# A change to a kernel

A Trainium2 kernel in raw Bass for eight cores. Each change is traced through the code before it is run; then its result is given, and at the end why.

## The inputs

From the reference program:

~~~python
kernel_name = 'mk_seq_preln_d1_jaxref_4096_63f434'
def setup_inputs(seed: int = 0):
    np.random.seed(seed)
    _w = jnp.asarray
    def _L0_attn_setup():
        import jax, jax.numpy as jnp
        import numpy as np
        HIDDEN = 4096
        NHQ = 32
        NHKV = 8
        HEAD_DIM = HIDDEN // NHQ
        THETA = 10000.0
        def _rope(x, theta_base):
            b, h, s, d = x.shape
            inv_freq = 1.0 / theta_base ** (jnp.arange(0, d, 2, dtype=jnp.float32)[:d // 2] / d)
            freqs = jnp.arange(s, dtype=jnp.float32)[:, None] * inv_freq[None, :]
            cos = jnp.cos(freqs).astype(x.dtype)
            sin = jnp.sin(freqs).astype(x.dtype)
            x1, x2 = (x[..., :d // 2], x[..., d // 2:])
            return jnp.concatenate([x1 * cos - x2 * sin, x2 * cos + x1 * sin], axis=-1)
        key = jax.random.key(seed)
        ks = jax.random.split(key, 5)
        std = 1.0 / np.sqrt(HIDDEN)
        x = jax.random.normal(ks[0], (2, 2048, HIDDEN), dtype=jnp.float32)
        Wq = jax.random.normal(ks[1], (HIDDEN, HIDDEN), dtype=jnp.float32) * std
        Wk = jax.random.normal(ks[2], (HIDDEN, NHKV * HEAD_DIM), dtype=jnp.float32) * std
        Wv = jax.random.normal(ks[3], (HIDDEN, NHKV * HEAD_DIM), dtype=jnp.float32) * std
        Wo = jax.random.normal(ks[4], (HIDDEN, HIDDEN), dtype=jnp.float32) * std
        return {'x': x, 'Wq': Wq, 'Wk': Wk, 'Wv': Wv, 'Wo': Wo}
    _L0_attn_in = _L0_attn_setup()
    def _L0_ffn_setup():
        import jax, jax.numpy as jnp
        import numpy as np
        LORA_R = 16
        SCALE = 16.0 / np.sqrt(16.0)
        NUM_EXPERTS = 4
        TOP_K = 2
        IN_F = 4096
        OUT_F = 4096
        key = jax.random.key(seed)
        k_x, k_a, k_b, k_r = jax.random.split(key, 4)
        x = jax.random.normal(k_x, (2, 2048, IN_F), dtype=jnp.float32)
        A = jax.random.normal(k_a, (NUM_EXPERTS, LORA_R, IN_F), dtype=jnp.float32) * (1.0 / np.sqrt(IN_F))
        B = jax.random.normal(k_b, (NUM_EXPERTS, OUT_F, LORA_R), dtype=jnp.float32) * 0.02
        Wr = jax.random.normal(k_r, (NUM_EXPERTS, IN_F), dtype=jnp.float32) * 0.02
        return {'x': x, 'A': A, 'B': B, 'Wr': Wr}
    _L0_ffn_in = _L0_ffn_setup()
    _d = {
        "L0_attn_x": _L0_attn_in["x"],
        "L0_attn_Wq": _L0_attn_in["Wq"],
        "L0_attn_Wk": _L0_attn_in["Wk"],
        "L0_attn_Wv": _L0_attn_in["Wv"],
        "L0_attn_Wo": _L0_attn_in["Wo"],
        "L0_ffn_A": _L0_ffn_in["A"],
        "L0_ffn_B": _L0_ffn_in["B"],
        "L0_ffn_Wr": _L0_ffn_in["Wr"],
    }
    _x0 = _d["L0_attn_x"]
    _d["L0_attn_x"] = jax.random.normal(jax.random.fold_in(jax.random.key(seed), 1), (8, 2048, 4096), dtype=_x0.dtype)
    del _x0
    return _d
~~~

## The kernel

This version passes the check below. Parts that the changes do not touch are left out, as marked.

~~~python
import numpy as np
import ml_dtypes
import concourse.bass as bass
import concourse.mybir as mybir
from concourse.bass_utils import run_bass_kernel_spmd
BFNP = ml_dtypes.bfloat16
F32 = mybir.dt.float32
F32R = mybir.dt.float32r
BF16 = mybir.dt.bfloat16
AX = mybir.AxisListType.X
OP = mybir.AluOpType
AF = mybir.ActivationFunctionType
NEG_SHIFT = -16.0
EPS = 1e-5
D = 4096
S = 2048
NCH = D // 128
NKV = 8
NG = 4
NT = S // 128
NE = 4
R = 16
ER = NE * R
EW = ER + NE + 1
SCL = float(1.0 / np.sqrt(128.0))
GQ = (1, 2, 3, 0)
TILES = tuple(4 * g + jl for g in range(NG) for jl in (3, 2, 1, 0))
STEPS = [(tp, j, i) for tp, j in enumerate(TILES) for i in range(j + 1)]
NSTEP = len(STEPS)
ENDS = [sum(j + 1 for j in TILES[:tp + 1]) - 1 for tp in range(NT)]
ONES_AT = {ENDS[tp] + 3: tp for tp in range(NT)}
OUT_AT = {ENDS[tp] + 5: tp for tp in range(NT)}
NTICK = NSTEP + 5
def stage_units(k):
    q = [(k, "Q", h, g) for h in range(4) for g in GQ]
    if k == 0:
        return [(k, c, 0, g) for g in range(NG) for c in "KV"] + q
    return q + [(k, c, 0, g) for c in "KV" for g in range(NG)]
UNITS = [u for k in range(NKV) for u in stage_units(k)]
NU = len(UNITS)
UNIT_NO = {u: n for n, u in enumerate(UNITS)}
ROPED = [u for u in UNITS if u[1] != "V"]
ROPE_NO = {u: n for n, u in enumerate(ROPED)}
HEADS = []
# ... lines 45 to 47 left out
HEAD_NO = {hd: n for n, hd in enumerate(HEADS)}
FIRST_UNIT = {hd: min(n for n, u in enumerate(UNITS) if u[:3] == hd) for hd in HEADS}
FINAL_UNIT = {hd: max(n for n, u in enumerate(UNITS) if u[:3] == hd) for hd in HEADS}
NBLK = 4 * len(HEADS)
def ropes_ready(k, g):
    need = [(k, "K", 0, gg) for gg in range(g + 1)] + [(k, "Q", h, g) for h in range(4)]
    return max(ROPE_NO[u] for u in need) + 1
def adds_of(tp):
    return max(1, TILES[tp])
ADDS_THROUGH = [sum(adds_of(t) for t in range(tp + 1)) for tp in range(NT)]
ADDS_STAGE = ADDS_THROUGH[-1]
def adds_at(step):
    k, s = divmod(step, NSTEP)
    tp, j, i = STEPS[s]
    before = ADDS_THROUGH[tp] - adds_of(tp)
    return k * ADDS_STAGE + before + max(1, i)
def blk_slot(b):
    return b if b < 8 else (b - 8) % 7
def blk_fill(b):
    return sum(1 for x in range(b + 1) if blk_slot(x) == blk_slot(b))
def unit_ticks(n):
    k, pos = divmod(n, 24)
    if n < 24 or (n < NU and pos >= 16):
        return 0, 0, 0
    if n < NU:
        return k - 1, NTICK * pos // 16, NTICK * (pos + 1) // 16
    u = n - NU
    first = 0 if u == 0 else min(NTICK, 16 + 5 * (u - 1))
    return 7, first, min(NTICK, 16 + 5 * u)
def by_dve(n):
    return 2 + n % 2
def evacs_dve(n):
    return sum(by_dve(m) for m in range(n))
def evacs_act(n):
    return 4 * n - evacs_dve(n)
NH = 39
NW = 3
NOUT = 8
NPU = NG * 32
def deltas_in(u):
    g, j = divmod(u, 32)
    if g == 0 or j < 2 or j > 10:
        return range(0)
    a = 0 if j == 2 else 2 + 4 * (j - 3)
    return range((g - 1) * 32 + a, (g - 1) * 32 + min(32, 2 + 4 * (j - 2)))
def build_program():
    nc = bass.Bass("TRN2", target_bir_lowering=False)
    x_d = nc.dram_tensor("x", [S, D], F32, kind="ExternalInput").ap()
    xt_d = nc.dram_tensor("xt", [NG, 32, 128, 512], F32, kind="ExternalInput").ap()
    wqkv_d = nc.dram_tensor("wqkv", [NKV, 6, 128, D], F32, kind="ExternalInput").ap()
    wo_d = nc.dram_tensor("wo", [32, 128, D], F32, kind="ExternalInput").ap()
    awr_d = nc.dram_tensor("awr", [128, NCH * EW], F32, kind="ExternalInput").ap()
    bcat_d = nc.dram_tensor("bcat", [128, D // 2], F32, kind="ExternalInput").ap()
    cost_d = nc.dram_tensor("cost", [128, S], F32, kind="ExternalInput").ap()
    sint_d = nc.dram_tensor("sint", [128, S], F32, kind="ExternalInput").ap()
    iden_d = nc.dram_tensor("iden", [128, 128], BF16, kind="ExternalInput").ap()
    idenf_d = nc.dram_tensor("idenf", [EW, EW], F32, kind="ExternalInput").ap()
    tri_d = nc.dram_tensor("tri", [128, 128], BF16, kind="ExternalInput").ap()
    out_d = nc.dram_tensor("out", [NG, 32, 128, 512], F32, kind="ExternalOutput").ap()
    wos_d = nc.dram_tensor("wos", [32, 128, D], BF16, kind="Internal").ap()
    ao_d = nc.dram_tensor("aod", [NG, 128, 28 * 512], BF16, kind="Internal").ap()
    backing_h = nc.sbuf_tensor("backing", [128, 212800], mybir.dt.uint8).__enter__()
    base_addr = nc.lookup_mloc(backing_h).addr
    def at(name, cols, dtype, off):
        size = 2 if dtype == BF16 else 4
        assert off + cols * size <= 212800 and off % 4 == 0
        return nc.alloc_sbuf_tensor_at(name, [128, cols], dtype, offset=base_addr + off)
    XQ = 131072
    EO = XQ + 28672
    KO = EO + 4096
    TO = KO + 8192
    WR = TO + 16384
    ES = WR + 14336
    RC = ES + 4096
    TT = RC + 2048
    CO = TT + 2048
# ... lines 124 to 154 left out
    cvals = small[:, 12:16]
    onec = small[:, 16:17]
    aoT = [at("aoT0", 28 * 512, BF16, 0), at("aoT1", 28 * 512, BF16, 3 * 32768)]
    h_off = ([28672, 30720] + [32768 + 2048 * i for i in range(16)]
# ... lines 159 to 164 left out
    AQ = XQ + 4096
    awr = at("awr_sb", NCH * EW, BF16, AQ)
    shift = at("shift", 512, F32, AQ + 4416)
    ssq = at("ssq", 512, F32, AQ + 4416 + 2048)
    sq = at("sq", 512, F32, AQ + 4416 + 4096)
    dring = [at("d0", 512, BF16, AQ + 4416 + 6144), at("d1", 512, BF16, TT), at("d2", 512, BF16, TT + 1024)]
    csum = at("csum", EW, F32, AQ + 4416 + 7168)
    idenf = at("idenf_sb", EW, F32, AQ + 4416 + 7168 + 288)
    bcat = at("bcat_sb", D // 2, BF16, EO)
    midsb = at("midsb", 512, F32, KO)
    gcm = at("gcm", 272, F32, KO + 2048)
    gtmp = at("gtmp", 272, F32, KO + 3136)
    gmidT = at("gmidT", 512, BF16, KO + 4224)
    gmid = at("gmid", 256, BF16, KO + 5248)
    gsm = at("gsm", 128, F32, KO + 5760)
    bank = [nc.psum_tensor(f"bank{i}", [128, 512], F32).__enter__()[:, :] for i in range(8)]
    pbank, sbank, obank = bank[0:2], bank[2:4], bank[4:6]
    nbank, mbank = bank[6], bank[7]
    lnbank = [b.bitcast(BF16) for b in bank[2:6]]
    mbank_bf = mbank.bitcast(BF16)
    dbank = bank[2:6]
    def sem(name):
        return nc.semaphore(name).__enter__()
    s_iden, s_tri, s_cos, s_sin, s_idf = (sem("iden_in"), sem("tri_in"), sem("cos_in"),
                                          sem("sin_in"), sem("idenf_in"))
    s_awr, s_bcat = sem("awr_in"), sem("bcat_in")
    s_x = [sem(f"x{i}_in") for i in range(4)]
    s_w = [sem(f"w{i}_in") for i in range(8)]
# ... lines 193 to 196 left out
    s_xl = [sem(f"xt{i}_in") for i in range(NOUT)]
    s_out = [sem(f"out{i}_done") for i in range(NOUT)]
    s_cv, s_bn, s_ag, s_nm = sem("consts"), sem("bnstats"), sem("bnaggr"), sem("nmean_done")
    s_ln1, s_rs, s_xn = sem("lnvar"), sem("negmr_done"), sem("normed")
    s_tp, s_evd, s_eva = sem("tile_transposed"), sem("xnT_by_dve"), sem("xnT_by_act")
    s_prj, s_blk = sem("unit_done"), sem("block_used")
    s_rr, s_rope = sem("rope_products"), sem("rope_done")
    s_vT, s_vtp, s_ve = sem("vT_evac"), sem("v_transposed"), sem("v_evac")
    s_sc, s_ex, s_tri_v, s_pv, s_es = (sem("scores_done"), sem("exp_done"), sem("tri_done"),
                                       sem("pv_done"), sem("rowsum_add"))
    s_n, s_ln, s_rcp, s_ao = sem("rowsum_bcast"), sem("rowsum_ln"), sem("rowsum_rcp"), sem("ao_done")
    s_wo, s_h, s_hb = sem("wo_unit_done"), sem("resid_done"), sem("h0_cast")
    s_shm, s_sh, s_d = sem("shift_mm"), sem("shift_done"), sem("d_done")
    s_sq, s_ss = sem("square_done"), sem("square_sum")
    s_mid, s_me, s_st, s_cs, s_csd = (sem("mid_mm"), sem("mid_evac"), sem("token_stats"),
                                      sem("colsum_mm"), sem("colsum_evac"))
    s_gv, s_gr, s_gx, s_gt, s_gte = (sem("gate_ops"), sem("rstd2_done"), sem("gate_exp"),
                                     sem("gmidT_mm"), sem("gmidT_evac"))
    s_dl, s_la = sem("delta_mm"), sem("delta_add")
    def qhead(k, g, hh, p0=0, p1=128):
        return qslot[(k % 2, g)][p0:p1, hh * 512:(hh + 1) * 512]
    def qtile(k, g, jl):
        return qslot[(k % 2, g)][:, :].rearrange("p (h t) -> p h t", t=512)[
            :, :, jl * 128:(jl + 1) * 128]
    def heads4(ap):
        return ap.rearrange("p (h q) -> p h q", q=128)
    def xchunk(g, ci):
        return xnT[:, (g * NCH + ci) * 512:(g * NCH + ci + 1) * 512]
    def x_fill(n):
        return (n % 4, n // 4 + 1) if n < 12 else ((n - 12) % 2, 4 + (n - 12) // 2)
    GATE_OPS = 18
    def tensor_program(e):
        def tile_transposes(n, q):
            src = xsn[x_fill(n)[0]]
            e.wait_ge(s_xn, 2 * n + q // 2 + 1)
            if n and q < by_dve(n - 1):
                e.wait_ge(s_evd, evacs_dve(n - 1) + q + 1)
            elif n:
                e.wait_ge(s_eva, evacs_act(n - 1) + q - by_dve(n - 1) + 1)
            for c in range(8):
                m = nc.tensor.transpose(lnbank[q][:, c * 128:(c + 1) * 128],
                                        src[:, (q * 8 + c) * 128:(q * 8 + c + 1) * 128],
                                        iden[:, :])
            m.then_inc(s_tp, 1)
        def score(step):
            k, s = divmod(step, NSTEP)
            tp, j, i = STEPS[s]
            g, jl = divmod(j, 4)
            if tp % 4 == 0 and i == 0:
                e.wait_ge(s_rope, ropes_ready(k, g))
            if step >= 2:
                e.wait_ge(s_ex, step - 1)
            nc.tensor.matmul(heads4(sbank[step % 2]), kt[:, i * 128:(i + 1) * 128],
                             qtile(k, g, jl), start=True, stop=True).then_inc(s_sc, 1)
        def values(step):
            k, s = divmod(step, NSTEP)
# ... lines 253 to 256 left out
            if i == 0 and tp % 4 == 0:
                e.wait_ge(s_ve, k * 4 + j // 4 + 1)
            e.wait_ge(s_ex, step + 1)
            if i == j:
                e.wait_ge(s_tri_v, t + 1)
            nc.tensor.matmul(obank[t % 2], vt[:, i * 128:(i + 1) * 128], ering[step % 4][:, :],
                             start=(i == 0), stop=(i == j)).then_inc(s_pv, 1)
        def row_sums(t):
            k, tp = divmod(t, NT)
            e.wait_ge(s_es, k * ADDS_STAGE + ADDS_THROUGH[tp])
            if t:
                e.wait_ge(s_ln, t)
            nc.tensor.matmul(nbank, onesr[:, :], esum[t % 2][:, :],
                             start=True, stop=True).then_inc(s_n, 1)
        def tick(k, s):
            if s < NSTEP:
                score(k * NSTEP + s)
            if s in ONES_AT:
                row_sums(k * NT + ONES_AT[s])
            if 2 <= s < NSTEP + 2:
                values(k * NSTEP + s - 2)
        def v_transposes(n):
            k, c, hh, g = UNITS[n]
            nv = k * 4 + g
            e.wait_ge(s_vT, nv + 1)
            if nv:
                e.wait_ge(s_ve, nv)
            for a in range(4):
                m = nc.tensor.transpose(mbank_bf[:, a * 128:(a + 1) * 128],
                                        tb[nv % 2][:, a * 128:(a + 1) * 128], iden[:, :])
            m.then_inc(s_vtp, 1)
        def tick_slots(n, span):
            k, a, b = unit_ticks(n)
            at_mm = {}
            for x in range(a, b):
                at_mm.setdefault((2 * (x - a) + 1) * span // (2 * (b - a)), []).append(x)
            return k, at_mm
        def bank_free(n):
            if n < 2:
                return
            u = UNITS[n - 2]
            if u[1] == "V":
                e.wait_ge(s_vT, u[0] * 4 + u[3] + 1)
            else:
                e.wait_ge(s_rr, 3 * (ROPE_NO[u] + 1))
        def delta(d):
            g, j = divmod(d, 32)
            if d % 32 == 0:
                e.wait_ge(s_gte, g + 1)
            if d == 0:
                e.wait_ge(s_bcat, 16)
            if d >= 4:
                e.wait_ge(s_la, d - 3)
            p0 = 64 * (j % 2)
            nc.tensor.matmul(dbank[d % 4], bcat[p0:p0 + 64, (j // 2) * 128:(j // 2 + 1) * 128],
                             gmidT[p0:p0 + 64, :], start=True, stop=True).then_inc(s_dl, 1)
        def mid_product(u):
            g, j = divmod(u, 32)
            e.wait_ge(s_d, u + 1)
            if u == 0:
                e.wait_ge(s_awr, 16)
            nc.tensor.matmul(mbank[0:EW, :], awr[:, j * EW:(j + 1) * EW], dring[u % 3][:, :],
                             start=(j == 0), stop=(j == 31)).then_inc(s_mid, 1)
        def shift_product(g):
            e.wait_ge(s_hb, g + 1)
            if g == 0:
                e.wait_ge(s_ve, 4 * NKV)
            else:
                e.wait_ge(s_me, g)
            nc.tensor.matmul(mbank, onesb[:, :], dring[(g * 32) % 3][:, :],
                             start=True, stop=True).then_inc(s_shm, 1)
        def column_sums():
            e.wait_ge(s_ln, NKV * NT)
            for ci in range(NCH):
                m = nc.tensor.matmul(nbank[:, 0:EW], onesb[:, :], awr[:, ci * EW:(ci + 1) * EW],
                                     start=(ci == 0), stop=(ci == NCH - 1))
            m.then_inc(s_cs, 1)
        def token_stats(g):
            e.wait_ge(s_me, g + 1)
            e.wait_ge(s_ss, 31 * (g + 1))
            if g == 0:
                e.wait_ge(s_csd, 1)
                e.wait_ge(s_idf, 16)
            else:
                e.wait_ge(s_gv, GATE_OPS * g)
            for t in range(4):
                nc.tensor.transpose(nbank[:, t * EW:(t + 1) * EW],
                                    midsb[0:EW, t * 128:(t + 1) * 128], idenf[0:EW, 0:EW])
            for t in range(4):
                m = nc.tensor.matmul(nbank[:, 4 * EW + t:4 * EW + t + 1],
                                     ssq[:, t * 128:(t + 1) * 128], onec[:, 0:1],
                                     start=True, stop=True)
            m.then_inc(s_st, 1)
        def gmid_transposes(g):
            e.wait_ge(s_gv, GATE_OPS * (g + 1))
            if g == 0:
                e.wait_ge(s_ex, NKV * NSTEP)
            else:
                e.wait_ge(s_la, g * 32)
            for p0 in (0, 64):
                for t in range(4):
                    m = nc.tensor.matmul(dbank[3][p0:p0 + 64, t * 128:(t + 1) * 128],
                                         gmid[:, t * 64:(t + 1) * 64], iden[:, :],
                                         start=True, stop=True)
            m.then_inc(s_gt, 1)
        e.wait_ge(s_iden, 16)
# ... lines 363 to 390 left out
        for u in range(NPU):
# ... lines 392 to 401 left out
            for ci in range(NCH):
                if j == 0 and ci == 28:
                    e.wait_ge(s_ao, 7 * NT + 4 * (g + 1))
                src = aoT[g % 2][:, ci * 512:(ci + 1) * 512] if ci < 28 else qhead(7, g, ci - 28)
                m = nc.tensor.matmul(pbank[u % 2], wob[u % NW][:, ci * 128:(ci + 1) * 128], src,
                                     start=(ci == 0), stop=(ci == NCH - 1))
                if ci == NCH - 1:
                    m.then_inc(s_wo, 1)
                for s in at_mm.get(ci, ()):
                    tick(ka, s)
                if u == 0 and ci == 15:
                    v_transposes(NU - 1)
                if ci % 8 == 5 and len(dl) > (ci // 8 - (4 - len(dl))) >= 0:
                    delta(dl[ci // 8 - (4 - len(dl))])
                if ci == 6 and j == 1 and g:
                    token_stats(g - 1)
                if ci == 8 and j == 2:
                    mid_product(u - 2)
                if ci == 12 and j == 2 and g:
                    gmid_transposes(g - 1)
                if ci == 16 and j == 1:
                    shift_product(g)
                if ci == 24 and u and j != 1:
                    mid_product(u - 1)
            if u == 31:
                column_sums()
        mid_product(NPU - 1)
        token_stats(NG - 1)
        gmid_transposes(NG - 1)
        for d in range(96, 128):
            delta(d)
    def scalar_program(e):
        def normalise(n, between):
# ... lines 435 to 443 left out
            e.wait_ge(s_nm, n + 1)
            nc.scalar.activation(negmr[p], nmean[p], AF.Identity, scale=rstd[p]).then_inc(s_rs, 1)
            e.wait_ge(s_rs, n + 1)
            nc.scalar.activation(xsn[b][:, 0:2048], xs[b][:, 0:2048], AF.Identity,
# ... lines 448 to 452 left out
        def evac_xnT(n):
            g, jl = divmod(n, 4)
            for q in range(by_dve(n), 4):
                dst = xnT[:, (g * NCH + q * 8) * 512:(g * NCH + q * 8 + 8) * 512].rearrange(
                    "p (a t) -> p a t", t=512)[:, :, jl * 128:(jl + 1) * 128]
                e.wait_ge(s_tp, 4 * n + q + 1)
                nc.scalar.activation(dst, heads4(lnbank[q]), AF.Identity).then_inc(s_eva, 1)
        def evac_vT(n):
            k, c, hh, g = UNITS[n]
            nv = k * 4 + g
            e.wait_ge(s_prj, n + 1)
            if k == 0:
                e.wait_ge(s_rope, ROPE_NO[(0, "K", 0, g)] + 1)
            else:
                e.wait_ge(s_rope, ROPE_NO[(k, "K", 0, NG - 1)] + 1)
            if nv >= 2:
                e.wait_ge(s_vtp, nv - 1)
            nc.scalar.activation(tb[nv % 2][:, :], pbank[n % 2], AF.Identity).then_inc(s_vT, 1)
        def evac_v(n):
            k, c, hh, g = UNITS[n]
            nv = k * 4 + g
            e.wait_ge(s_vtp, nv + 1)
            if k:
                e.wait_ge(s_pv, k * NSTEP)
            nc.scalar.activation(vt[:, g * 512:(g + 1) * 512], mbank_bf[:, 0:512],
                                 AF.Identity).then_inc(s_ve, 1)
        def exponentials(step):
            e.wait_ge(s_sc, step + 1)
            if step >= 4:
                e.wait_ge(s_pv, step - 3)
                e.wait_ge(s_es, adds_at(step - 4))
            nc.scalar.activation(ering[step % 4][:, :], sbank[step % 2], AF.Exp,
                                 bias=cvals[:, 3:4], scale=cvals[:, 2:3]).then_inc(s_ex, 1)
        def inverse_sums(t):
            e.wait_ge(s_n, t + 1)
            if t:
                e.wait_ge(s_ao, t)
            nc.scalar.activation(rcp[:, :], nbank, AF.Ln).then_inc(s_ln, 1)
            e.wait_ge(s_ln, t + 1)
            nc.scalar.activation(rcp[:, :], rcp[:, :], AF.Exp, scale=-1.0).then_inc(s_rcp, 1)
        def tick(k, s):
            if s < NSTEP:
                exponentials(k * NSTEP + s)
            if s in ONES_AT:
                inverse_sums(k * NT + ONES_AT[s])
        def square(u):
            g, j = divmod(u, 32)
            e.wait_ge(s_d, u + 1)
            if j == 0:
                if g:
                    e.wait_ge(s_st, g)
                else:
                    e.wait_ge(s_aod[1], 16 * 7)
                nc.scalar.activation(ssq[:, :], dring[u % 3][:, :], AF.Square).then_inc(s_sq, 1)
                return
            if 31 * g + j - 1 >= 1:
                e.wait_ge(s_ss, 31 * g + j - 1)
            nc.scalar.activation(sq[:, :], dring[u % 3][:, :], AF.Square).then_inc(s_sq, 1)
        def evac_mid(g):
            e.wait_ge(s_mid, 32 * (g + 1))
            if g:
                e.wait_ge(s_st, g)
            nc.scalar.activation(midsb[0:EW, :], mbank[0:EW, :], AF.Identity).then_inc(s_me, 1)
        def gate_rows(g):
            e.wait_ge(s_gv, GATE_OPS * g + 4)
            nc.scalar.activation(gsm[:, 16:20], gsm[:, 12:16], AF.Ln,
                                 bias=cvals[:, 0:1]).then_inc(s_gr, 1)
            e.wait_ge(s_gr, 2 * g + 1)
            nc.scalar.activation(gsm[:, 20:24], gsm[:, 16:20], AF.Exp,
                                 scale=cvals[:, 1:2]).then_inc(s_gr, 1)
            e.wait_ge(s_gv, GATE_OPS * g + 13)
            nc.scalar.activation(gsm[:, 64:80], gsm[:, 48:64], AF.Exp).then_inc(s_gx, 1)
        def evac_gmidT(g):
            e.wait_ge(s_gt, g + 1)
            if g:
                e.wait_ge(s_dl, 32 * g)
            nc.scalar.activation(gmidT[:, :], dbank[3], AF.Identity).then_inc(s_gte, 1)
        e.wait_ge(s_cv, 8)
        for n in range(NT):
            def between(n=n):
                if n:
                    evac_xnT(n - 1)
# ... lines 535 to 572 left out
            if g and j == 2:
                evac_gmidT(g - 1)
        square(NPU - 1)
        evac_mid(NG - 1)
        gate_rows(NG - 1)
        evac_gmidT(NG - 1)
    def vector_program(e):
        def stats(n):
            p = n % 2
            b, fill = x_fill(n)
            e.wait_ge(s_x[b], 16 * fill)
            if n:
                e.wait_ge(s_ag, n)
            for su in range(8):
                nc.vector.bn_stats(bst[:, 6 * su:6 * (su + 1)],
                                   xs[b][:, 512 * su:512 * (su + 1)]).then_inc(s_bn, 1)
            e.wait_ge(s_bn, 8 * (n + 1))
            if n >= 2:
                e.wait_ge(s_rs, n - 1)
            nc.vector.bn_aggr(agg[p], bst[:, :]).then_inc(s_ag, 1)
            e.wait_ge(s_ag, n + 1)
            nc.vector.tensor_scalar(nmean[p], agg[p][:, 0:1], -1.0, 0.0,
                                    OP.mult, OP.add).then_inc(s_nm, 1)
        def evac_xnT(n, q):
            g, jl = divmod(n, 4)
            dst = xnT[:, (g * NCH + q * 8) * 512:(g * NCH + q * 8 + 8) * 512].rearrange(
                "p (a t) -> p a t", t=512)[:, :, jl * 128:(jl + 1) * 128]
            e.wait_ge(s_tp, 4 * n + q + 1)
            nc.vector.tensor_copy(dst, heads4(lnbank[q])).then_inc(s_evd, 1)
        def rope(n):
# ... lines 603 to 614 left out
            elif (k == 0 and hh == 0 and g == GQ[0]) or (k and c == "Q" and hh == 0 and g == GQ[0]):
                e.wait_ge(s_vtp, 4 * k if k else 4)
            nc.vector.tensor_tensor(tb[0][:, :], p, cost[:, c0:c0 + 512], OP.mult).then_inc(s_rr, 1)
            nc.vector.tensor_tensor(tb[1][0:64, :], p[64:128, :], sint[64:128, c0:c0 + 512],
                                    OP.mult).then_inc(s_rr, 1)
            nc.vector.tensor_tensor(tb[1][64:128, :], p[0:64, :], sint[0:64, c0:c0 + 512],
                                    OP.mult).then_inc(s_rr, 1)
            if c == "K":
                dst = kt[:, c0:c0 + 512]
                if k:
                    e.wait_ge(s_sc, k * NSTEP)
            else:
                dst = qhead(k, g, hh)
# ... lines 628 to 631 left out
            e.wait_ge(s_rr, 3 * (no + 1))
            nc.vector.tensor_tensor(dst, tb[0][:, :], tb[1][:, :], OP.add).then_inc(s_rope, 1)
        def accumulate(step):
            k, s = divmod(step, NSTEP)
            tp, j, i = STEPS[s]
            t = k * NT + tp
            er = ering[step % 4]
            e.wait_ge(s_ex, step + 1)
            if i == j:
                nc.vector.tensor_tensor(heads4(er[:, :]), heads4(er[:, :]),
                                        tri[:, :].unsqueeze(1).broadcast_to([128, 4, 128]),
                                        OP.mult).then_inc(s_tri_v, 1)
                e.wait_ge(s_tri_v, t + 1)
            if i == 0 and j:
# ... lines 646 to 650 left out
            elif i == 1:
                nc.vector.tensor_tensor(esum[t % 2][:, :], ering[(step - 1) % 4][:, :], er[:, :],
                                        OP.add).then_inc(s_es, 1)
            else:
                e.wait_ge(s_es, adds_at(step) - 1)
                nc.vector.tensor_tensor(esum[t % 2][:, :], esumf[t % 2], er[:, :],
                                        OP.add).then_inc(s_es, 1)
        def attention_out(t):
            k, tp = divmod(t, NT)
            g, jl = divmod(TILES[tp], 4)
            e.wait_ge(s_rcp, t + 1)
            e.wait_ge(s_pv, k * NSTEP + ENDS[tp] + 1)
            nc.vector.tensor_tensor(qtile(k, g, jl), heads4(obank[t % 2]), heads4(rcp[:, :]),
                                    OP.mult).then_inc(s_ao, 1)
        def tick(k, s):
            if s in OUT_AT:
                attention_out(k * NT + OUT_AT[s])
            if s < NSTEP:
                accumulate(k * NSTEP + s)
        def residual(u):
            hs = h[u % NH]
            e.wait_ge(s_xl[u % NOUT], 16 * (u // NOUT + 1))
            e.wait_ge(s_wo, u + 1)
            nc.vector.tensor_tensor(hs[:, :], pbank[u % 2], hs[:, :], OP.add).then_inc(s_h, 1)
        def cast_first(g):
            u = g * 32
            e.wait_ge(s_h, u + 1)
            if u >= 3:
                e.wait_ge(s_mid, u - 2)
                e.wait_ge(s_sq, u - 2)
            else:
                e.wait_ge(s_aod[1], 16 * 7)
                e.wait_ge(s_aod[2], 16 * 7)
                e.wait_ge(s_aod[3], 16 * 7)
            nc.vector.tensor_copy(dring[u % 3][:, :], h[u % NH][:, :]).then_inc(s_hb, 1)
        def shift_copy(g):
            e.wait_ge(s_shm, g + 1)
            nc.vector.tensor_copy(shift[:, :], mbank).then_inc(s_sh, 1)
            e.wait_ge(s_sh, g + 1)
        def centre(u):
            e.wait_ge(s_h, u + 1)
            if u >= 3:
                e.wait_ge(s_mid, u - 2)
                e.wait_ge(s_sq, u - 2)
            elif u:
                e.wait_ge(s_vtp, 4 * NKV)
            nc.vector.tensor_tensor(dring[u % 3][:, :], h[u % NH][:, :], shift[:, :],
                                    OP.subtract).then_inc(s_d, 1)
        def gates(g):
            n0 = GATE_OPS * g
            mt = nbank[:, 0:4 * EW].rearrange("p (t v) -> p t v", v=EW)
            cm = gcm[:, :].rearrange("p (t v) -> p t v", v=EW - 1)
            tm = gtmp[:, :].rearrange("p (t v) -> p t v", v=EW - 1)
            lg = cm[:, :, ER:ER + NE]
            sums = [128, 4, EW - 1]
            four = [128, 4, NE]
            def row(c):
                return gsm[:, c:c + 4]
            def row3(c, shape):
                return row(c).unsqueeze(2).broadcast_to(shape)
            def grid(c):
                return gsm[:, c:c + 16].rearrange("p (t v) -> p t v", v=NE)
            e.wait_ge(s_st, g + 1)
            if g == 0:
                e.wait_ge(s_csd, 1)
            nc.vector.tensor_scalar(row(0).unsqueeze(2), mt[:, :, EW - 1:EW], 1.0 / D, 0.0,
                                    OP.mult, OP.add).then_inc(s_gv, 1)
            nc.vector.tensor_scalar(row(4), nbank[:, 4 * EW:4 * EW + 4], 1.0 / D, 0.0,
                                    OP.mult, OP.add).then_inc(s_gv, 1)
            e.wait_ge(s_gv, n0 + 2)
            nc.vector.tensor_tensor(row(8), row(0), row(0), OP.mult).then_inc(s_gv, 1)
            e.wait_ge(s_gv, n0 + 3)
            nc.vector.tensor_tensor(row(12), row(4), row(8), OP.subtract).then_inc(s_gv, 1)
            nc.vector.tensor_tensor(tm, csum[:, 0:EW - 1].unsqueeze(1).broadcast_to(sums),
                                    row3(0, sums), OP.mult).then_inc(s_gv, 1)
            e.wait_ge(s_gv, n0 + 5)
            nc.vector.tensor_tensor(cm, mt[:, :, 0:EW - 1], tm, OP.subtract).then_inc(s_gv, 1)
            e.wait_ge(s_gv, n0 + 6)
            e.wait_ge(s_gr, 2 * g + 2)
            nc.vector.tensor_tensor(cm, cm, row3(20, sums), OP.mult).then_inc(s_gv, 1)
            e.wait_ge(s_gv, n0 + 7)
            nc.vector.tensor_reduce(row(24), lg, AX, OP.max).then_inc(s_gv, 1)
            e.wait_ge(s_gv, n0 + 8)
            nc.vector.tensor_tensor(grid(32), lg, row3(24, four), OP.is_equal).then_inc(s_gv, 1)
            e.wait_ge(s_gv, n0 + 9)
            nc.vector.scalar_tensor_tensor(grid(32), grid(32), -1e30, lg,
                                           OP.mult, OP.add).then_inc(s_gv, 1)
            e.wait_ge(s_gv, n0 + 10)
            nc.vector.tensor_reduce(row(28), grid(32), AX, OP.max).then_inc(s_gv, 1)
            e.wait_ge(s_gv, n0 + 11)
            nc.vector.tensor_tensor(grid(80), lg, row3(28, four), OP.is_ge).then_inc(s_gv, 1)
            nc.vector.tensor_tensor(grid(48), lg, row3(24, four), OP.subtract).then_inc(s_gv, 1)
            e.wait_ge(s_gv, n0 + 13)
            e.wait_ge(s_gx, g + 1)
            nc.vector.tensor_tensor(grid(96), grid(64), grid(80), OP.mult).then_inc(s_gv, 1)
            e.wait_ge(s_gv, n0 + 14)
            nc.vector.tensor_reduce(row(112), grid(96), AX, OP.add).then_inc(s_gv, 1)
            e.wait_ge(s_gv, n0 + 15)
            nc.vector.reciprocal(row(116), row(112)).then_inc(s_gv, 1)
            e.wait_ge(s_gv, n0 + 16)
            nc.vector.scalar_tensor_tensor(grid(96), grid(96), 4.0, row3(116, four),
                                           OP.mult, OP.mult).then_inc(s_gv, 1)
            e.wait_ge(s_gv, n0 + 17)
            if g:
                e.wait_ge(s_gt, g)
            nc.vector.tensor_tensor(
                gmid[:, :].rearrange("p (t a r) -> p t a r", t=4, a=NE),
                cm[:, :, 0:ER].rearrange("p t (a r) -> p t a r", r=R),
                grid(96).unsqueeze(3).broadcast_to([128, 4, NE, R]), OP.mult).then_inc(s_gv, 1)
        def add_delta(d):
            hs = h[d % NH]
            e.wait_ge(s_dl, d + 1)
            nc.vector.tensor_tensor(hs[:, :], dbank[d % 4], hs[:, :], OP.add).then_inc(s_la, 1)
        nc.vector.memset(onesf[:, :], 1.0).then_inc(s_cv, 1)
        nc.vector.memset(onesb[:, :], 1.0 / 128.0).then_inc(s_cv, 1)
        nc.vector.memset(onec[:, :], 1.0).then_inc(s_cv, 1)
        nc.vector.memset(cvals[:, 0:1], EPS).then_inc(s_cv, 1)
        nc.vector.memset(cvals[:, 1:2], -0.5).then_inc(s_cv, 1)
# ... lines 769 to 790 left out
        for u in range(NPU):
# ... lines 792 to 807 left out
            if u == 31:
                e.wait_ge(s_cs, 1)
                nc.vector.tensor_scalar(csum[:, :], nbank[:, 0:EW], 128.0, 0.0,
                                        OP.mult, OP.add).then_inc(s_csd, 1)
        gates(NG - 1)
        for d in range(96, 128):
            add_delta(d)
    def sync_program(e):
        def load_x(n):
            b, fill = x_fill(n)
            if n >= 4:
                prev = max(m for m in range(n) if x_fill(m)[0] == b)
                e.wait_ge(s_tp, 4 * (prev + 1))
            e.dma_start(xs[b][:, :], x_d[n * 128:(n + 1) * 128, :]).then_inc(s_x[b], 16)
        def load_wo(u):
            buf = u % NW
            if u == 0:
                e.wait_ge(s_rope, len(ROPED))
                for i in range(4):
                    e.wait_ge(s_conv[i], 16 * 32)
            elif u == 2:
                e.wait_ge(s_prj, UNIT_NO[(7, "V", 0, 2)] + 1)
            elif u >= NW:
                e.wait_ge(s_wo, u - NW + 1)
            e.dma_start(wob[buf][:, :], wos_d[u % 32:u % 32 + 1, :, :]).then_inc(s_wol[buf], 16)
        def load_ao(g):
            if g == 0:
                e.wait_ge(s_prj, UNIT_NO[(7, "V", 0, 0)] + 1)
            elif g == 1:
                e.wait_ge(s_prj, NU)
            else:
                e.wait_ge(s_wo, 32 * (g - 1))
            e.wait_ge(s_aod[g], 16 * 7)
            e.dma_start(aoT[g % 2][:, :], ao_d[g:g + 1, :, :]).then_inc(s_aol[g % 2], 16)
        def load_xt(u):
            g, j = divmod(u, 32)
            if u < NH:
                e.wait_ge(s_prj, h_free[u] + 1)
            else:
                e.wait_ge(s_out[(u - NH) % NOUT], 16 * ((u - NH) // NOUT + 1))
            if u >= NOUT:
                e.wait_ge(s_h, u - NOUT + 1)
            e.dma_start(h[u % NH][:, :], xt_d[g:g + 1, j:j + 1, :, :]).then_inc(s_xl[u % NOUT], 16)
        def store(d):
            g, j = divmod(d, 32)
            e.wait_ge(s_la, d + 1)
            if d >= NOUT:
                e.wait_ge(s_out[d % NOUT], 16 * (d // NOUT))
            e.dma_start(out_d[g:g + 1, j:j + 1, :, :], h[d % NH][:, :]).then_inc(s_out[d % NOUT], 16)
        load_x(0)
        e.dma_start(iden[:, :], iden_d[:, :]).then_inc(s_iden, 16)
        e.dma_start(tri[:, :], tri_d[:, :]).then_inc(s_tri, 16)
# ... lines 860 to 865 left out
        for k in range(7):
            for g in range(NG):
                e.wait_ge(s_ao, k * NT + 4 * (g + 1))
                e.dma_start(ao_d[g:g + 1, :, k * 2048:(k + 1) * 2048],
                            qslot[(k % 2, g)][:, :]).then_inc(s_aod[g], 16)
        e.wait_ge(s_aod[3], 16 * 7)
        e.dma_start(idenf[0:EW, :], idenf_d[:, :]).then_inc(s_idf, 16)
        load_wo(0)
        load_wo(1)
# ... lines 875 to 891 left out
    def gpsimd_program(e):
# ... lines 893 to 916 left out
                conv += 1
        for i in (1, 2, 3):
            e.wait_ge(s_aod[i], 16 * 7)
        e.dma_start(awr[:, :], awr_d[:, :]).then_inc(s_awr, 16)
        for u in range(NPU):
            g, j = divmod(u, 32)
            if j:
                e.wait_ge(s_sq, u + 1)
                if 31 * g + j - 1:
                    e.wait_ge(s_ss, 31 * g + j - 1)
                nc.gpsimd.tensor_tensor(ssq[:, :], ssq[:, :], sq[:, :], OP.add).then_inc(s_ss, 1)
            if u == 30:
                e.wait_ge(s_pv, NKV * NSTEP)
                e.wait_ge(s_es, NKV * ADDS_STAGE)
                e.dma_start(bcat[:, :], bcat_d[:, :]).then_inc(s_bcat, 16)
    with nc.Block() as block:
        @block.tensor
        def _(e):
            tensor_program(e)
        @block.scalar
        def _(e):
            scalar_program(e)
        @block.vector
        def _(e):
            vector_program(e)
        @block.sync
        def _(e):
            sync_program(e)
        @block.gpsimd
        def _(e):
            gpsimd_program(e)
# ... lines 948 to 963 left out
def column_blocks(w):
    n = w.shape[1] // 128
    return np.ascontiguousarray(
        w.reshape(NCH, 128, n, 128).transpose(2, 1, 0, 3).reshape(n, 128, D))
# ... lines 968 to 1006 left out
~~~

## The check

Each version is built for the chip and then run in the instruction-level simulator with its race detector on. The run must end, and the outputs must be finite and agree with the reference within bounds. A version can fail by a data race, a semaphore race, a deadlock, NaN or inf, wrong values, a read of memory that it has not written, or a refusal by the build. The simulator fills memory that was never written with NaN and refuses most reads of bytes that still belong to an earlier tile. The race detector takes semaphore waits and drains, with what follows from them, as order. Queue order serves between TensorE's matmuls and transposes, except in the row-tile case below; on another engine it does not order a compute instruction's write after an earlier compute instruction's read, whatever the distance. It also counts as data races, when nothing orders them, two engines on one PSUM bank and 32-partition quadrant, reads included; two matmuls from different row tiles of one tiling mode into one bank and quadrant; and two Pool instructions in which different Q7 cores both read or both write the same 16 partitions, the cores being counted from each operand's start partition. A wait on an engine's compute instruction covers its earlier compute instructions. Most reads of SBUF or PSUM bytes last written under another tensor's name are refused, padding included.

## Change 1, to the kernel above

~~~diff
--- before.py
+++ after.py
@@ -90,6 +90,10 @@
         return range(0)
     a = 0 if j == 2 else 2 + 4 * (j - 3)
     return range((g - 1) * 32 + a, (g - 1) * 32 + min(32, 2 + 4 * (j - 2)))
+def by_pool(d):
+    return d >= 96 and d % 3 == 2
+def pool_adds(d):
+    return sum(1 for x in range(96, d) if by_pool(x))
 def build_program():
     nc = bass.Bass("TRN2", target_bir_lowering=False)
     x_d = nc.dram_tensor("x", [S, D], F32, kind="ExternalInput").ap()
@@ -170,6 +174,7 @@
     dring = [at("d0", 512, BF16, AQ + 4416 + 6144), at("d1", 512, BF16, TT), at("d2", 512, BF16, TT + 1024)]
     csum = at("csum", EW, F32, AQ + 4416 + 7168)
     idenf = at("idenf_sb", EW, F32, AQ + 4416 + 7168 + 288)
+    spare = [shift, sq]
     bcat = at("bcat_sb", D // 2, BF16, EO)
     midsb = at("midsb", 512, F32, KO)
     gcm = at("gcm", 272, F32, KO + 2048)
@@ -212,7 +217,8 @@
                                       sem("colsum_mm"), sem("colsum_evac"))
     s_gv, s_gr, s_gx, s_gt, s_gte = (sem("gate_ops"), sem("rstd2_done"), sem("gate_exp"),
                                      sem("gmidT_mm"), sem("gmidT_evac"))
-    s_dl, s_la = sem("delta_mm"), sem("delta_add")
+    s_dcp = sem("delta_copy")
+    s_dl, s_la, s_lap = sem("delta_mm"), sem("delta_add"), sem("delta_add_pool")
     def qhead(k, g, hh, p0=0, p1=128):
         return qslot[(k % 2, g)][p0:p1, hh * 512:(hh + 1) * 512]
     def qtile(k, g, jl):
@@ -224,7 +230,7 @@
         return xnT[:, (g * NCH + ci) * 512:(g * NCH + ci + 1) * 512]
     def x_fill(n):
         return (n % 4, n // 4 + 1) if n < 12 else ((n - 12) % 2, 4 + (n - 12) // 2)
-    GATE_OPS = 18
+    GATE_OPS = 19
     def tensor_program(e):
         def tile_transposes(n, q):
             src = xsn[x_fill(n)[0]]
@@ -306,7 +312,9 @@
             if d == 0:
                 e.wait_ge(s_bcat, 16)
             if d >= 4:
-                e.wait_ge(s_la, d - 3)
+                e.wait_ge(s_la, d - 3 - pool_adds(d - 3))
+            if pool_adds(d - 3):
+                e.wait_ge(s_dcp, pool_adds(d - 3))
             p0 = 64 * (j % 2)
             nc.tensor.matmul(dbank[d % 4], bcat[p0:p0 + 64, (j // 2) * 128:(j // 2 + 1) * 128],
                              gmidT[p0:p0 + 64, :], start=True, stop=True).then_inc(s_dl, 1)
@@ -331,9 +339,19 @@
                 m = nc.tensor.matmul(nbank[:, 0:EW], onesb[:, :], awr[:, ci * EW:(ci + 1) * EW],
                                      start=(ci == 0), stop=(ci == NCH - 1))
             m.then_inc(s_cs, 1)
+        def token_squares(g):
+            e.wait_ge(s_ss, 30 * (g + 1))
+            if g:
+                e.wait_ge(s_la, 32 * g)
+            else:
+                e.wait_ge(s_ex, NKV * NSTEP)
+            for t in range(4):
+                m = nc.tensor.matmul(dbank[0][:, t:t + 1],
+                                     ssq[:, t * 128:(t + 1) * 128], onec[:, 0:1],
+                                     start=True, stop=True)
+            m.then_inc(s_st, 1)
         def token_stats(g):
             e.wait_ge(s_me, g + 1)
-            e.wait_ge(s_ss, 31 * (g + 1))
             if g == 0:
                 e.wait_ge(s_csd, 1)
                 e.wait_ge(s_idf, 16)
@@ -342,9 +360,10 @@
             for t in range(4):
                 nc.tensor.transpose(nbank[:, t * EW:(t + 1) * EW],
                                     midsb[0:EW, t * 128:(t + 1) * 128], idenf[0:EW, 0:EW])
+            e.wait_ge(s_sq, 32 * (g + 1))
             for t in range(4):
-                m = nc.tensor.matmul(nbank[:, 4 * EW + t:4 * EW + t + 1],
-                                     ssq[:, t * 128:(t + 1) * 128], onec[:, 0:1],
+                m = nc.tensor.matmul(nbank[:, 4 * EW + t:4 * EW + 1 + t],
+                                     sq[:, t * 128:(t + 1) * 128], onec[:, 0:1],
                                      start=True, stop=True)
             m.then_inc(s_st, 1)
         def gmid_transposes(g):
@@ -413,6 +432,8 @@
                     v_transposes(NU - 1)
                 if ci % 8 == 5 and len(dl) > (ci // 8 - (4 - len(dl))) >= 0:
                     delta(dl[ci // 8 - (4 - len(dl))])
+                if ci == 30 and j == 0 and g:
+                    token_squares(g - 1)
                 if ci == 6 and j == 1 and g:
                     token_stats(g - 1)
                 if ci == 8 and j == 2:
@@ -425,6 +446,7 @@
                     mid_product(u - 1)
             if u == 31:
                 column_sums()
+        token_squares(NG - 1)
         mid_product(NPU - 1)
         token_stats(NG - 1)
         gmid_transposes(NG - 1)
@@ -500,27 +522,27 @@
             e.wait_ge(s_d, u + 1)
             if j == 0:
                 if g:
-                    e.wait_ge(s_st, g)
+                    e.wait_ge(s_st, 2 * g)
                 else:
                     e.wait_ge(s_aod[1], 16 * 7)
                 nc.scalar.activation(ssq[:, :], dring[u % 3][:, :], AF.Square).then_inc(s_sq, 1)
                 return
-            if 31 * g + j - 1 >= 1:
-                e.wait_ge(s_ss, 31 * g + j - 1)
+            if 30 * g + j - 1 >= 1:
+                e.wait_ge(s_ss, 30 * g + j - 1)
             nc.scalar.activation(sq[:, :], dring[u % 3][:, :], AF.Square).then_inc(s_sq, 1)
         def evac_mid(g):
             e.wait_ge(s_mid, 32 * (g + 1))
             if g:
-                e.wait_ge(s_st, g)
+                e.wait_ge(s_st, 2 * g)
             nc.scalar.activation(midsb[0:EW, :], mbank[0:EW, :], AF.Identity).then_inc(s_me, 1)
         def gate_rows(g):
-            e.wait_ge(s_gv, GATE_OPS * g + 4)
+            e.wait_ge(s_gv, GATE_OPS * g + 5)
             nc.scalar.activation(gsm[:, 16:20], gsm[:, 12:16], AF.Ln,
                                  bias=cvals[:, 0:1]).then_inc(s_gr, 1)
             e.wait_ge(s_gr, 2 * g + 1)
             nc.scalar.activation(gsm[:, 20:24], gsm[:, 16:20], AF.Exp,
                                  scale=cvals[:, 1:2]).then_inc(s_gr, 1)
-            e.wait_ge(s_gv, GATE_OPS * g + 13)
+            e.wait_ge(s_gv, GATE_OPS * g + 14)
             nc.scalar.activation(gsm[:, 64:80], gsm[:, 48:64], AF.Exp).then_inc(s_gx, 1)
         def evac_gmidT(g):
             e.wait_ge(s_gt, g + 1)
@@ -576,6 +598,13 @@
         evac_mid(NG - 1)
         gate_rows(NG - 1)
         evac_gmidT(NG - 1)
+        for d in range(96, 128):
+            if by_pool(d):
+                n = pool_adds(d)
+                e.wait_ge(s_dl, d + 1)
+                if n >= 2:
+                    e.wait_ge(s_lap, n - 1)
+                nc.scalar.activation(spare[n % 2][:, :], dbank[d % 4], AF.Identity).then_inc(s_dcp, 1)
     def vector_program(e):
         def stats(n):
             p = n % 2
@@ -710,47 +739,51 @@
                 return row(c).unsqueeze(2).broadcast_to(shape)
             def grid(c):
                 return gsm[:, c:c + 16].rearrange("p (t v) -> p t v", v=NE)
-            e.wait_ge(s_st, g + 1)
+            e.wait_ge(s_st, 2 * g + 1)
             if g == 0:
                 e.wait_ge(s_csd, 1)
+            nc.vector.tensor_scalar(row(4), dbank[0][:, 0:4], 1.0 / D, 0.0,
+                                    OP.mult, OP.add).then_inc(s_gv, 1)
+            e.wait_ge(s_st, 2 * g + 2)
             nc.vector.tensor_scalar(row(0).unsqueeze(2), mt[:, :, EW - 1:EW], 1.0 / D, 0.0,
-                                    OP.mult, OP.add).then_inc(s_gv, 1)
-            nc.vector.tensor_scalar(row(4), nbank[:, 4 * EW:4 * EW + 4], 1.0 / D, 0.0,
                                     OP.mult, OP.add).then_inc(s_gv, 1)
             e.wait_ge(s_gv, n0 + 2)
             nc.vector.tensor_tensor(row(8), row(0), row(0), OP.mult).then_inc(s_gv, 1)
             e.wait_ge(s_gv, n0 + 3)
-            nc.vector.tensor_tensor(row(12), row(4), row(8), OP.subtract).then_inc(s_gv, 1)
+            nc.vector.tensor_tensor(row(8), row(4), row(8), OP.subtract).then_inc(s_gv, 1)
+            e.wait_ge(s_gv, n0 + 4)
+            nc.vector.scalar_tensor_tensor(row(12), nbank[:, 4 * EW:4 * EW + 4], 1.0 / D,
+                                           row(8), OP.mult, OP.add).then_inc(s_gv, 1)
             nc.vector.tensor_tensor(tm, csum[:, 0:EW - 1].unsqueeze(1).broadcast_to(sums),
                                     row3(0, sums), OP.mult).then_inc(s_gv, 1)
-            e.wait_ge(s_gv, n0 + 5)
+            e.wait_ge(s_gv, n0 + 6)
             nc.vector.tensor_tensor(cm, mt[:, :, 0:EW - 1], tm, OP.subtract).then_inc(s_gv, 1)
-            e.wait_ge(s_gv, n0 + 6)
+            e.wait_ge(s_gv, n0 + 7)
             e.wait_ge(s_gr, 2 * g + 2)
             nc.vector.tensor_tensor(cm, cm, row3(20, sums), OP.mult).then_inc(s_gv, 1)
-            e.wait_ge(s_gv, n0 + 7)
+            e.wait_ge(s_gv, n0 + 8)
             nc.vector.tensor_reduce(row(24), lg, AX, OP.max).then_inc(s_gv, 1)
-            e.wait_ge(s_gv, n0 + 8)
+            e.wait_ge(s_gv, n0 + 9)
             nc.vector.tensor_tensor(grid(32), lg, row3(24, four), OP.is_equal).then_inc(s_gv, 1)
-            e.wait_ge(s_gv, n0 + 9)
+            e.wait_ge(s_gv, n0 + 10)
             nc.vector.scalar_tensor_tensor(grid(32), grid(32), -1e30, lg,
                                            OP.mult, OP.add).then_inc(s_gv, 1)
-            e.wait_ge(s_gv, n0 + 10)
+            e.wait_ge(s_gv, n0 + 11)
             nc.vector.tensor_reduce(row(28), grid(32), AX, OP.max).then_inc(s_gv, 1)
-            e.wait_ge(s_gv, n0 + 11)
+            e.wait_ge(s_gv, n0 + 12)
             nc.vector.tensor_tensor(grid(80), lg, row3(28, four), OP.is_ge).then_inc(s_gv, 1)
             nc.vector.tensor_tensor(grid(48), lg, row3(24, four), OP.subtract).then_inc(s_gv, 1)
-            e.wait_ge(s_gv, n0 + 13)
+            e.wait_ge(s_gv, n0 + 14)
             e.wait_ge(s_gx, g + 1)
             nc.vector.tensor_tensor(grid(96), grid(64), grid(80), OP.mult).then_inc(s_gv, 1)
-            e.wait_ge(s_gv, n0 + 14)
+            e.wait_ge(s_gv, n0 + 15)
             nc.vector.tensor_reduce(row(112), grid(96), AX, OP.add).then_inc(s_gv, 1)
-            e.wait_ge(s_gv, n0 + 15)
+            e.wait_ge(s_gv, n0 + 16)
             nc.vector.reciprocal(row(116), row(112)).then_inc(s_gv, 1)
-            e.wait_ge(s_gv, n0 + 16)
+            e.wait_ge(s_gv, n0 + 17)
             nc.vector.scalar_tensor_tensor(grid(96), grid(96), 4.0, row3(116, four),
                                            OP.mult, OP.mult).then_inc(s_gv, 1)
-            e.wait_ge(s_gv, n0 + 17)
+            e.wait_ge(s_gv, n0 + 18)
             if g:
                 e.wait_ge(s_gt, g)
             nc.vector.tensor_tensor(
@@ -758,6 +791,8 @@
                 cm[:, :, 0:ER].rearrange("p t (a r) -> p t a r", r=R),
                 grid(96).unsqueeze(3).broadcast_to([128, 4, NE, R]), OP.mult).then_inc(s_gv, 1)
         def add_delta(d):
+            if by_pool(d):
+                return
             hs = h[d % NH]
             e.wait_ge(s_dl, d + 1)
             nc.vector.tensor_tensor(hs[:, :], dbank[d % 4], hs[:, :], OP.add).then_inc(s_la, 1)
@@ -850,7 +885,10 @@
             e.dma_start(h[u % NH][:, :], xt_d[g:g + 1, j:j + 1, :, :]).then_inc(s_xl[u % NOUT], 16)
         def store(d):
             g, j = divmod(d, 32)
-            e.wait_ge(s_la, d + 1)
+            if by_pool(d):
+                e.wait_ge(s_lap, pool_adds(d) + 1)
+            else:
+                e.wait_ge(s_la, d + 1 - pool_adds(d))
             if d >= NOUT:
                 e.wait_ge(s_out[d % NOUT], 16 * (d // NOUT))
             e.dma_start(out_d[g:g + 1, j:j + 1, :, :], h[d % NH][:, :]).then_inc(s_out[d % NOUT], 16)
@@ -920,15 +958,22 @@
         e.dma_start(awr[:, :], awr_d[:, :]).then_inc(s_awr, 16)
         for u in range(NPU):
             g, j = divmod(u, 32)
-            if j:
+            if 1 <= j < 31:
                 e.wait_ge(s_sq, u + 1)
-                if 31 * g + j - 1:
-                    e.wait_ge(s_ss, 31 * g + j - 1)
+                if 30 * g + j - 1:
+                    e.wait_ge(s_ss, 30 * g + j - 1)
                 nc.gpsimd.tensor_tensor(ssq[:, :], ssq[:, :], sq[:, :], OP.add).then_inc(s_ss, 1)
             if u == 30:
                 e.wait_ge(s_pv, NKV * NSTEP)
                 e.wait_ge(s_es, NKV * ADDS_STAGE)
                 e.dma_start(bcat[:, :], bcat_d[:, :]).then_inc(s_bcat, 16)
+        for d in range(96, 128):
+            if by_pool(d):
+                hs = h[d % NH]
+                n = pool_adds(d)
+                e.wait_ge(s_dcp, n + 1)
+                nc.gpsimd.tensor_tensor(hs[:, :], spare[n % 2][:, :], hs[:, :],
+                                        OP.add).then_inc(s_lap, 1)
     with nc.Block() as block:
         @block.tensor
         def _(e):
~~~

### Trace

1. Hunks in order.
 - `by_pool(d)` is true for d = 98, 101, ..., 125 (ten values). `pool_adds(d)` counts those below d.
 - `spare = [shift, sq]` is a list of two existing F32 tensors of 512 columns. Semaphores `s_dcp` and `s_lap` are new. `GATE_OPS` goes from 18 to 19.
 - `delta` gets new counts on `s_la` and a wait on `s_dcp`.
 - `token_squares(g)` is new: four matmuls of `ssq` into `dbank[0]` (bank 2), incrementing `s_st`. `token_stats` now uses `sq` and waits on `s_sq`, not `s_ss`.
 - Calls are at ci 30 of j 0 (g ≥ 1), and after the loop.
 - ScalarE: `square`, `evac_mid` and `gate_rows` get new counts. A tail copies `dbank[d % 4]` to `spare`.
 - VectorE: `gates` is reordered with one more op, and `add_delta` skips Pool deltas.
 - `store` waits on `s_lap` or `s_la`. Pool adds only for 1 ≤ j < 31, then runs a tail of ten adds into `h`.

2. Pool and `s_ss`. Each group now gives 30 increments, for j = 1..30. At g=0, j=1 there is no wait on `s_ss`; at j=2 it waits for 1; at j=30 for 29, making 30. At g=1, j=1 it waits for 30, and j=30 makes 60. Does `square` agree? At j=31 of g=0 it waits for `30*0 + 30 = 30`, the j=30 add, which was the last Pool reader of `sq`. At j=1 of g=1 it waits for 30, which does not cover the PE read of the j=31 square. That read is in `token_stats(0)`, and the preceding `square(32)` on the same queue waited for `s_st >= 2`. Counts and overwrites are both ordered.

3. `s_st`. PE issues squares(0), stats(0), squares(1), stats(1) and so on, one increment each, so squares(g) gives 2g+1 and stats(g) gives 2g+2. `square` at j=0 of group g waits for 2g, so stats(g-1) is done and, with it, the earlier squares(g-1) that reads `ssq`. `evac_mid(g)` waits for 2g before overwriting `midsb`. Every increment comes from one queue, in order; no wait is ambiguous.

4. Does the split sum lose or double a term? `ssq` takes j=0 from ScalarE and j=1..30 from Pool. `token_squares(g)` waits for `s_ss >= 30*(g+1)`. `sq` holds j=31 when `s_sq >= 32*(g+1)`, and the next ScalarE square waits for stats(g), so it cannot be overwritten early. The op `row(12) = nbank/D + row(8)`, with row(8) = ssq/D − mean², gives the full variance. It has one PSUM input and one SBUF input, within the Trainium skill's PSUM page limit of one PSUM tensor input for VectorE.

5. `gates` counts: 1 row(4), 2 row(0), 3 row(8) square, 4 row(8) subtract, 5 row(12), 6 tm, 7 cm, 8 cm scaled, 9 max, 10 is_equal, 11 masked, 12 second max, 13 is_ge, 14 grid(48), 15 product, 16 sum, 17 reciprocal, 18 grid(96), 19 gmid. The printed waits 2, 3, 4, 6, 7, ..., 12, 14, ..., 18 each cover the producer of the next operand. ScalarE waits for 5 (row 12 written) and 14 (grid 48 written). The total of 19 matches `GATE_OPS`. The in-place row(8) at op 4 follows a wait for op 3. Rewriting row(4) in the next group follows a wait for 18 in the last, past its reader at op 4.

6. Bank 2. Who used `dbank[0]` before `token_squares`? For g=0 it was `sbank[0]`, read by exponentials: `e.wait_ge(s_ex, NKV * NSTEP)`. For g ≥ 1 it held deltas: `s_la >= 32*g`. That value is reached because group g-1's deltas run in group g at j 2..10, before the call at u = 32(g+1). The first value read is by VectorE op 1 after `s_st >= 2g+1`. The next write, `delta(32g)`, waits for `s_gte >= g+1`, which follows `s_gt` and then all 19 gate ops. Meanwhile `token_stats` writes bank 6 and `gmid_transposes` bank 5. No second engine is in bank 2 during the read.

7. Can the new placement stall? At u=32, ci=30, PE waits for `s_ss` 30, needing `square(30)`, hence `centre(30)`, hence `s_mid >= 28`: issued long before. `token_stats(0)` at u=33 waits for `s_sq >= 32`, which is `square(31)`; `evac_mid(0)` must also precede `square(32)` on ScalarE, as `s_me` already required. After the loop squares(3) needs `s_ss` 120, from `square(126)`, with `centre(126)` needing `s_mid >= 124`: satisfied. stats(3) needs `square(127)`; that waits for 120 and for `centre(127)`, which needs `s_mid >= 125`. No cycle appears. ScalarE lines 535 to 572 and VectorE lines 792 to 807 are left out, so exact positions there are not seen.

8. `delta` waits. d=98: `s_la >= 95`, no pool wait. d=102: pool_adds(99)=1, so `s_la >= 98` and `s_dcp >= 1`. The non-Pool deltas 0..97 are 98 in number and delta 98 is copied, so bank 4 (`dbank[2]`) is free. d=127: pool_adds(124)=9, `s_la >= 115`, `s_dcp >= 9`; Pool deltas up to 123 number nine (98..122). All agree. Row tiles: d and d−4 have the same j parity, and the earlier one has been evacuated.

9. `spare` reuse. n=0 (d=98) writes `shift`: its last reader is `centre(127)` on VectorE, before the gates(3) ops whose `s_gv` PE awaited before `s_gt`, which `evac_gmidT(3)` awaited. n=1 (d=101) writes `sq`: stats(3) is earlier on PE than those transposes, and Pool's last `sq` read is under `s_ss` 120. n=2 waits for `s_lap >= 1`, the Pool read of slot 0; n=9 for 8, the read of n=7. Same tensor names, so no alias arises.

10. Pool tail. It reads `spare` after `s_dcp >= n+1`; `h[d % 39]` was written by `residual(d)`, covered through `s_dl` and the gate chain. Both inputs and the output are SBUF, fp32, with all 128 partitions, so no PSUM operand reaches Pool. Slots are distinct for d = 98..125, and no later `load_xt` reuses them, since u − 39 is at most 88. `store(98)` waits for `s_lap >= 1`; `store(99)` for `s_la >= 99` (0..97 and 99); `store(127)` for 118 = 128 − 10. The VectorE total is 118, so the waits are reachable. Of Pool's work the ScalarE tail waits only on earlier adds, and the Pool tail only on copies: no cycle between the two.

11. Weighing: no fault was found in the counts, buffers or banks. The riskiest access is the write of `spare` over `shift` and `sq`, closed by `e.wait_ge(s_dl, d + 1)` through the gate and `s_gt` chain, with `e.wait_ge(s_lap, n - 1)` for reuse. What remains is the left-out loop order on ScalarE and VectorE. The forecast is that the version passes.

Verdict before the run: it passes the check (chance of passing: 90 in 100).

### Result

The version passed the check. It also gave the right result on a Trainium2 chip.

## Why change 1 passed

A near version failed with a data race:

~~~text
PsumBankConflict: PSUM bank conflict (core 0): DVE READ(bank6) and the earlier PE WRITE(bank6) both use PSUM bank 6, partitions 0-31, and nothing orders them: the earlier instruction is PE instruction #10228 and engine DVE is only synchronized with PE instructions through #10213.
Prior Instruction I-13815 :  PE Matmult out=[dt.float32@bank6_set+283:[[512, 128], [1, 1]]] in=[dt.float32@small_86_set+16:[[20, 128], [1, 1]], dt.float32@sq_134_set+384:[[512, 128], [1, 128]]] start_tensor_calc=True stop_tensor_calc=True tile_size=(128, 128) tile_position=(0, 0)  update:S[token_stats]++1
[cut]
~~~

From that version to this one (the hunks that bear on the fault; 2 others are left out):

~~~diff
--- before.py
+++ after.py
@@ -342,11 +342,10 @@
         def token_squares(g):
             e.wait_ge(s_ss, 30 * (g + 1))
-            if g == 0:
-                e.wait_ge(s_csd, 1)
-                e.wait_ge(s_idf, 16)
-            else:
-                e.wait_ge(s_gv, GATE_OPS * g)
+            if g:
+                e.wait_ge(s_la, 32 * g)
+            else:
+                e.wait_ge(s_ex, NKV * NSTEP)
             for t in range(4):
-                m = nc.tensor.matmul(nbank[:, 4 * EW + t:4 * EW + t + 1],
+                m = nc.tensor.matmul(dbank[0][:, t:t + 1],
                                      ssq[:, t * 128:(t + 1) * 128], onec[:, 0:1],
                                      start=True, stop=True)
@@ -359,5 +363,5 @@
             e.wait_ge(s_sq, 32 * (g + 1))
             for t in range(4):
-                m = nc.tensor.matmul(nbank[:, 4 * EW + 4 + t:4 * EW + 5 + t],
+                m = nc.tensor.matmul(nbank[:, 4 * EW + t:4 * EW + 1 + t],
                                      sq[:, t * 128:(t + 1) * 128], onec[:, 0:1],
                                      start=True, stop=True)
@@ -739,5 +743,5 @@
             if g == 0:
                 e.wait_ge(s_csd, 1)
-            nc.vector.tensor_scalar(row(4), nbank[:, 4 * EW:4 * EW + 4], 1.0 / D, 0.0,
+            nc.vector.tensor_scalar(row(4), dbank[0][:, 0:4], 1.0 / D, 0.0,
                                     OP.mult, OP.add).then_inc(s_gv, 1)
             e.wait_ge(s_st, 2 * g + 2)
~~~

The change splits the row statistics over two PE increments, and VectorE's first `gates` op starts after only the first: `e.wait_ge(s_st, 2 * g + 1)`. PE then goes on to `token_stats(g)`, which writes `nbank`, bank 6. The early read is safe because `token_squares` puts its sums in `dbank[0]`, bank 2, and row(4) is read from there. In `gates`, VectorE touches bank 6 only after `e.wait_ge(s_st, 2 * g + 2)`. Bank 2 stays free: `delta(32g)` waits for `s_gte`, which follows `s_gt` and all 19 gate ops. Before the write, `s_ex` (g = 0) or `s_la` (g ≥ 1) retires the earlier readers of bank 2.

The near version kept those sums in `nbank`. The named write is column 283 = 4·69 + 4 + 3, with `sq` at offset 384: the t = 3 `sq` product of `token_stats`, PE #10228. DVE was ordered only through #10213. The printed part of the message does not name the DVE instruction; by elimination it is the row(4) read of `nbank[:, 4 * EW:4 * EW + 4]`, columns 276 to 279, the only bank 6 read in `gates` ahead of `e.wait_ge(s_st, 2 * g + 2)`. Separate columns do not help. The deciding rule is the message's, one bank and the same partitions with no order, and the Trainium skill's PSUM page agrees that disjoint columns of one bank and quadrant still collide. The near version on a chip: not run.

The trace in hindsight. The forecast was right. Step 6 decided it: it traced the earlier users of bank 2, the gate chain before its next write, and "Meanwhile `token_stats` writes bank 6", which is the separation the near version lacked. Steps 3 and 5 supplied the `s_st` and `s_gv` counts it rests on. Step 11 put the `spare` write first among the risks, while the near version broke at the split statistics that step 6 had closed. Step 7 left the ScalarE and VectorE loop order open because those lines are left out; the passing simulator run settles that the order does not deadlock there, and the chip run also finished with the right result.

To carry over. When one PE completion is split in two so that VectorE can read the first part early, check that PE's remaining writes go to another PSUM bank or quadrant than that read, or are ordered after it; separate columns of one bank and quadrant are not enough.
